# A change to a kernel

A Trainium2 kernel in raw Bass. Each change is traced through the code before it is run; then its result is given, and at the end why.

## The inputs

The reference program's inputs, by name, type and shape:

~~~text
x: float32 [32, 64, 256]
ctx_2048: float32 [32, 64, 256]
mask_BxS2_bf1: bool [32, 64]
L0_attn_wq: float32 [256, 256]
L0_attn_bq: float32 [256]
L0_attn_wk: float32 [256, 256]
L0_attn_bk: float32 [256]
L0_attn_wv: float32 [256, 256]
L0_attn_bv: float32 [256]
L0_attn_wo: float32 [256, 256]
L0_attn_bo: float32 [256]
L0_xattn_Wq: float32 [256, 256]
L0_xattn_Wk: float32 [256, 64]
L0_xattn_Wv: float32 [256, 64]
L0_xattn_Wo: float32 [256, 256]
L0_ffn_gate_w: float32 [8, 256]
L0_ffn_w_gate: float32 [8, 256, 176]
L0_ffn_w_up: float32 [8, 256, 176]
L0_ffn_w_down: float32 [8, 176, 256]
L0_ffn_shgate_w: float32 [256]
L0_ffn_shw_gate: float32 [256, 352]
L0_ffn_shw_up: float32 [256, 352]
L0_ffn_shw_down: float32 [352, 256]
~~~

## The kernel

This version passes the check below. Parts that the changes do not touch are left out, as marked.

~~~python
from contextlib import ExitStack
import numpy as np
import concourse.bass as bass
from concourse import mybir
F32 = mybir.dt.float32
U32 = mybir.dt.uint32
I32 = mybir.dt.int32
U8 = mybir.dt.uint8
BF16 = mybir.dt.bfloat16
F32R = mybir.dt.float32r
ALU = mybir.AluOpType
ACT = mybir.ActivationFunctionType
AX = mybir.AxisListType
P = 128
B, S, D = 32, 64, 256
TILES = B * S // P
KC = D // P
HEADS, DH = 16, 16
GROUPS = 4
SEQS = P // S
HALF = HEADS // 2
NE, H = 8, 176
HC = H // 2
HS = 352
HS_LAST = HS - 2 * P
ROUTE = NE + 1
SLOT_TILES = 2 * TILES + NE - 1
SPARE = SLOT_TILES * P + 2
REGION = B * S + P
ZERO_ROW = NE * REGION
# ... lines 31 to 37 stand in the diff
CHOICE_COLS = sum(CHOICE_PARTS.values())
W_GU = 0
W_DOWN = W_GU + NE * KC * 2 * H
W_SHGATE = W_DOWN + NE * 2 * D
W_SHUP = W_SHGATE + KC * HS
W_SHDOWN = W_SHUP + KC * HS
W_END = W_SHDOWN + 3 * D
FIRST_SPLIT = 1
W_PARTS = 14
WARM_UP = 7
W_PART = -(-W_END // (2 * W_PARTS)) * 2
W_ALL = W_PART * W_PARTS
STEADY = range(6, TILES - 2)
LN_EPS = 1e-5
DEN_EPS = 1e-8
BIG = float(np.finfo(np.float32).max)
def wait(eng, sem, count):
    if isinstance(count, int) and count <= 0:
        return
    eng.wait_ge(sem, count)
def has(t, ahead):
    return not isinstance(t, int) or 0 <= t + ahead < TILES
def splits(t):
    return not isinstance(t, int) or 0 <= t - FIRST_SPLIT < W_PARTS
def attention_iterations(eng, body, last, before_0, before_1):
    for t in range(-1, STEADY.start):
        if t == 0:
            before_0()
        if t == 1:
            before_1()
        body(t, t % 2)
    with eng.Fori(0, len(STEADY) // 2) as pair:
        t = STEADY.start + 2 * pair
        body(t, 0)
        body(t + 1, 1)
    for t in range(STEADY.stop, last):
        body(t, t % 2)
def spread(ap, axis, n):
    shape = list(ap.shape)
    shape[axis] = n
    return ap.broadcast_to(shape)
def build(nc, a, out):
    with ExitStack() as ctx:
        def sb(name, shape, dt=F32):
            return ctx.enter_context(nc.sbuf_tensor(name, shape, dt))
        def sem(name):
            return ctx.enter_context(nc.semaphore(name))
        ident = sb("ident", [P, P])
        neg_half = sb("neg_half", [P, 1])
        eps = sb("eps", [P, 1])
        early = sb("early", [P, 1])
        minus_one = sb("minus_one", [P, 1])
        quarter = sb("quarter", [P, 1])
        out_rows = sb("out_rows", [P, TILES])
        spare_rows = sb("spare_rows", [P, SLOT_TILES])
        rev8 = sb("rev8", [P, NE])
        not_first = [sb(f"not_first{b}", [P, NE, n + 1]) for b, (_, n) in enumerate(BATCHES)]
        iota_slot = sb("iota_slot", [P, SLOT_TILES])
        base = sb("base", [P, NE])
        base_tile = sb("base_tile", [P, NE])
        region_row = sb("region_row", [P, NE])
        ones8 = sb("ones8", [P, NE])
        before_b = sb("before_b", [P, P], BF16)
        ones_b = sb("ones_b", [P, P], BF16)
        zeros = sb("zeros", [P, ROW])
        w_hi = sb("w_hi", [P, W_ALL], F32R)
        w_lo = sb("w_lo", [P, W_ALL], F32R)
        x_all = sb("x_all", [P, TILES, D])
        st3 = sb("st3", [P, 6])
        mv3 = sb("mv3", [P, 2])
        neg_mean3 = sb("neg_mean3", [P, 1])
        ve3 = sb("ve3", [P, 1])
        rs3 = sb("rs3", [P, TILES])
        nb3 = sb("nb3", [P, TILES])
        xn3 = sb("xn3", [P, D])
        x_send = sb("x_send", [P, TILES, ROW])
        lg = sb("lg", [P, TILES, NE + 1])
        lgs = sb("lgs", [P, TILES, NE])
        pe8 = sb("pe8", [P, TILES, NE])
        psum8 = sb("psum8", [P, TILES])
        hot = sb("hot", [P, 2, TILES, NE])
        tops = sb("tops", [P, 2, TILES])
        choice1 = sb("choice1", [P, CHOICE_COLS * BATCHES[1][1]])
        count1 = sb("count1", [P, NE * (2 * BATCHES[1][1] + 1)])
        hot_b = sb("hot_b", [P, 2, TILES * NE], BF16)
        upto = [sb(f"upto{b}", [P, NE, n + 1]) for b, (_, n) in enumerate(BATCHES)]
# ... lines 124 to 233 left out
        names = """x_first x_second x_rest w_kv b_kv w_q w_cross const_in ident_in heads_in mask_in ctx_in0 ctx_in1 w_out consts_v consts_p early_exp
# ... lines 235 to 243 left out
            s_xT_mm s_xh_ready s_xl_ready s_gate_mm s_up_mm
            s_th_ready s_gg_ready s_h_ready hT_mm s_hh_ready s_hl_ready s_down_mm x3_ready
            xs_in0 xs_in1 xs_in2 xs_in3
            e_xT_mm e_xh_ready e_xl_ready gu_mm e_th_ready e_gg_ready e_h_ready e_hT_mm e_hh_ready e_hl_ready
# ... lines 248 to 250 left out
        sm = {n: sem(n) for n in names.split()}
# ... lines 252 to 261 left out
        def _(sp):
# ... lines 263 to 286 left out
            for b in range(len(BATCHES)):
# ... lines 288 to 323 left out
            sp.wait_ge(sm["sent0"], 2 * 16 * BATCHES[0][1])
# ... lines 325 to 332 left out
            sp.wait_ge(sm["sent1"], 2 * 16 * BATCHES[1][1])
# ... lines 334 to 354 left out
        def _(pool):
# ... lines 356 to 359 left out
                pool.wait_ge(mv_sem, n)
                nc.gpsimd.tensor_tensor(ve, mv, eps[:, :], ALU.add).then_inc(ve_sem, 1)
                pool.wait_ge(ve_sem, n)
                nc.gpsimd.tensor_tensor(rs, ve, neg_half[:, :], ALU.pow).then_inc(rs_sem, 1)
            def rstd1(t):
                wait(pool, sm["ln1_done"], t)
                rstd(mv1[:, 1:2], st1[:, 0:1], rs1[:, :], sm["ln1_mv"], sm["ln1_ve"], sm["ln1_rs"], t + 1)
            def rstd2(t):
                wait(pool, sm["ln2_done"], t)
                rstd(mv2[:, 1:2], st2[:, 0:1], rs2[:, :], sm["ln2_mv"], sm["ln2_ve"], sm["ln2_rs"], t + 1)
            def rstd3(t):
                wait(pool, sm["ln3_rs"], t)
                rstd(mv3[:, 1:2], ve3[:, :], rs3[:, bass.ds(t, 1)], sm["ln3_mv"], sm["ln3_ve"], sm["ln3_rs"], t + 1)
                pool.wait_ge(sm["neg_mean_ready"], t + 1)
                pool.wait_ge(sm["ln3_rs"], t + 1)
                nc.gpsimd.tensor_tensor(nb3[:, bass.ds(t, 1)], neg_mean3[:, :], rs3[:, bass.ds(t, 1)], ALU.mult).then_inc(sm["ln3_nb"], 1)
            def add_bo(t):
                pool.wait_ge(sm["ln1_done"], t + 1)
                xt = x_all[:, bass.ds(t, 1), :].rearrange("p t d -> p (t d)")
                nc.gpsimd.tensor_tensor(xt, xt, bo[:, :], ALU.add).then_inc(sm["xbo_ready"], 1)
            def score_bias(t):
                wait(pool, sm["sc_ready"], t)
                ko = spread(key_off[:, bass.ds(t, 1), :], 1, HEADS)
                nc.gpsimd.tensor_tensor(bias_t[:, :].rearrange("p (h k) -> p h k", h=HEADS),
                                        alibi[:, :].rearrange("p (h k) -> p h k", h=HEADS), ko,
                                        ALU.add).then_inc(sm["bias_ready"], 1)
            def subtract_max(t):
                pool.wait_ge(sm["smax_ready"], t + 1)
                v = sc[:, :].rearrange("p (h k) -> p h k", h=HEADS)
                nc.gpsimd.tensor_tensor(v, v, spread(smax[:, :].rearrange("p (h o) -> p h o", o=1), 2, S),
                                        ALU.subtract).then_inc(sm["sub_ready"], 1)
            def split_low(c, half):
                pool.wait_ge(sm["w_hi_ready"], c + 1)
                cols = bass.ds(c * W_PART, W_PART)
                nc.gpsimd.tensor_tensor(w_lo[:, cols], w_stage[:, half, :], w_hi[:, cols].bitcast(F32),
                                        ALU.subtract).then_inc(sm["w_lo_ready"], 1)
            def row_ids():
                pool.wait_ge(sm["const_in"], 16 * W_CONST)
                nc.gpsimd.tensor_copy(x_send[:, :, D:D + 1].rearrange("p t o -> p (t o)"), out_rows[:, :]).then_inc(sm["ids_ready"], 1)
                nc.gpsimd.memset(x_send[:, :, D + 2:D + 3], 1.0).then_inc(sm["ids_ready"], 1)
            def send(t, b):
                pool.wait_ge(sm["pos_ready"], b + 1)
                pool.wait_ge(sm["fields_ready"], b + 1)
                pool.wait_ge(sm["ids_ready"], 2)
                pool.wait_ge(sm["row_ready"], t + 1)
                for r in range(2):
                    nc.gpsimd.indirect_dma_start(
                        out=xs_d[:, :], out_offset=bass.IndirectOffsetOnAxis(ap=pos[:, t, r:r + 1], axis=0),
                        in_=x_send[:, t, :], in_offset=None).then_inc(sm[f"sent{b}"], 16)
            def body(t, q):
                if has(t, -2):
                    subtract_max(t - 2)
                if has(t, 0):
                    add_bo(t)
                if has(t, -1):
                    score_bias(t - 1)
                if has(t, -3):
                    rstd3(t - 3)
                if has(t, 0):
                    rstd2(t)
                if has(t, 2):
                    rstd1(t + 2)
                if splits(t):
                    split_low(t - FIRST_SPLIT, 1 - q)
            nc.gpsimd.memset(zeros[:, :], 0.0).then_inc(sm["zeros_ready"], 1)
            rstd1(0)
            def before_0():
                pool.wait_ge(sm["w_out"], 16 * W_OUT)
            def before_1():
                pool.wait_ge(sm["mask_in"], 16 * W_MASK)
                pool.wait_ge(sm["consts_v"], 11)
                row_ids()
            attention_iterations(pool, body, TILES, before_0, before_1)
            subtract_max(TILES - 2)
            score_bias(TILES - 1)
            rstd3(TILES - 3)
            send(0, 0)
            send(1, 0)
            subtract_max(TILES - 1)
            rstd3(TILES - 2)
# ... lines 440 to 448 stand in the diff
                alone(pool, sm["pool_passed"])
# ... lines 450 to 456 stand in the diff
                nc.gpsimd.tensor_tensor(yg[:, k, :, 0, :], yg[:, k, :, 0, :], yg[:, k, :, 1, :], ALU.add).then_inc(sm["ysum_ready"], 1)
            for k in range(PAIRS):
                sum_y(k)
        @block.tensor
        def _(pe):
            T = nc.tensor
            def transpose_x(t):
                pe.wait_ge(sm["ln1_done"], t + 1)
                wait(pe, sm["xn2T_ready"], t - 1)
                for k in range(KC):
                    mm = T.transpose(ps[:, A0, k * P:(k + 1) * P], xn1[:, k * P:(k + 1) * P], ident[:, :])
                mm.then_inc(sm["xn1T_mm"], 1)
            def project_kv(t):
                pe.wait_ge(sm["xn1T_ready"], t + 1)
                if isinstance(t, int) and t == 0:
                    pe.wait_ge(sm["w_kv"], 16 * KC)
                for k in range(KC):
                    mm = T.matmul(ps[:, A2, :], xn1T[:, k, :], wkv[:, k, :], start=(k == 0), stop=(k == KC - 1))
                mm.then_inc(sm["kv_mm"], 1)
            def project_q(t):
                if isinstance(t, int) and t == 0:
                    pe.wait_ge(sm["w_q"], 16)
                for c in range(KC):
                    for k in range(KC):
                        mm = T.matmul(ps[:, A0, (KC + c) * P:(KC + c + 1) * P], wq[:, k, c * P:(c + 1) * P], xn1T[:, k, :],
                                      start=(k == 0), stop=(k == KC - 1))
                mm.then_inc(sm["q_mm"], 1)
            def key_value(t):
                pe.wait_ge(sm["kf_ready"], t + 1)
                pe.wait_ge(sm["v_ready"], t + 1)
                wait(pe, sm["x1_ready"], t)
                alone(pe, sm["pe_passed"])
                for s in range(SEQS):
                    rows = slice(s * S, (s + 1) * S)
                    for c in range(2):
                        for j in range(4):
                            g = c * 4 + j
                            mm = T.matmul(ps[32 * j:32 * j + 32, (A2, A1)[s], c * 33:c * 33 + 33],
                                          kf[rows, g * 32:g * 32 + 32], vo[rows, g, :], start=True, stop=True)
                mm.then_inc(sm["kvs_mm"], 1)
            def query_kv(t):
                pe.wait_ge(sm["kvs_ready"], t + 1)
                pe.wait_ge(sm["qf_ready"], t + 1)
                for c in range(2):
                    for s in range(SEQS):
                        mm = T.matmul(ps[s * S:(s + 1) * S, A1, c * (P + HALF):(c + 1) * (P + HALF)],
                                      qf[:, c, s * S:(s + 1) * S], kv_bd[:, s, c, :], start=True, stop=True)
                mm.then_inc(sm["numden_mm"], 1)
            def transpose_o(t):
                pe.wait_ge(sm["o_ready"], t + 1)
                for k in range(KC):
                    mm = T.transpose(ps[:, A1, k * P:(k + 1) * P], o[:, k * P:(k + 1) * P], ident[:, :])
                mm.then_inc(sm["oT_mm"], 1)
            def project_attn(t):
                pe.wait_ge(sm["oT_ready"], t + 1)
                for k in range(KC):
                    mm = T.matmul(ps[:, A1, 0:D], oT[:, k, :], wo[:, k, :], start=(k == 0), stop=(k == KC - 1))
                mm.then_inc(sm["attn_mm"], 1)
            def transpose_x2(t):
                pe.wait_ge(sm["q1_ready"], 2 * (t + 2 if has(t, 1) else t + 1))
                pe.wait_ge(sm["ln2_done"], t + 1)
                for k in range(KC):
                    mm = T.transpose(ps[:, A0, k * P:(k + 1) * P], xn2[:, k * P:(k + 1) * P], ident[:, :])
                mm.then_inc(sm["xn2T_mm"], 1)
            def project_ctx(t, q):
                pe.wait_ge(sm[f"ctx_in{q}"], 8 * (t - q) + 16)
                wait(pe, sm["sc_ready"], t)
                for k in range(KC):
                    T.matmul(ps[:, B2, 0:P], xwk[:, k, :], ctxT[:, q, k, :], start=(k == 0), stop=(k == KC - 1))
                for s in range(SEQS):
                    for r in range(2):
                        for k in range(KC):
                            mm = T.matmul(ps[r * S:(r + 1) * S, B2, 256 + s * S:256 + (s + 1) * S],
                                          ctxT[:, q, k, s * S:(s + 1) * S], xwv[:, k, :],
                                          start=(k == 0), stop=(k == KC - 1))
                mm.then_inc(sm["ckv_mm"], 1)
            def project_q2(t):
                pe.wait_ge(sm["xn2T_ready"], t + 1)
                wait(pe, sm["xn3T_ready"], t - 2)
                for c in range(KC):
# ... lines 537 to 599 left out
            def ranks(b):
                t0, n = BATCHES[b]
                bank = RANKS[b]
                hots = slice(t0 * NE, (t0 + n) * NE)
# ... lines 604 to 684 left out
            def shared_gate_up(t, p):
                pe.wait_ge(sm["s_xl_ready"], t + 1)
                wait(pe, sm["s_h_ready"], t - 1)
                shared_half(GT + p, W_SHGATE, p, sm["s_gate_mm"])
                shared_half(UP + p, W_SHUP, p, sm["s_up_mm"])
            def drain_gate(t):
                pe.wait_ge(sm["s_xl_ready"], t + 1)
                wait(pe, sm["x3_ready"], t)
                shared_half(A1, W_SHGATE, t % 2, sm["s_gate_mm"])
# ... lines 694 to 754 left out
            for t in range(DRAIN_SHARED, EARLY_SHARED):
# ... lines 756 to 758 left out
                if t + 1 < EARLY_SHARED:
# ... lines 760 to 777 left out
            def gate_up(i, p, e):
# ... lines 779 to 783 left out
                mm.then_inc(sm["gu_mm"], 1)
# ... lines 785 to 799 left out
            pe.wait_ge(sm["s_h_ready"], EARLY_SHARED - 1)
            transpose_slots(1, 1)
            shared_down(EARLY_SHARED - 2, 0)
            transpose_sh(EARLY_SHARED - 1, 1)
            expert = {}
            for i in range(SLOT_TILES + 2):
                p = i % 2
                late = EARLY_SHARED + i - SLOT_TILES
# ... lines 808 to 816 left out
                if i == 0:
                    shared_down(EARLY_SHARED - 1, 1)
                if i == 2:
                    pe.wait_ge(sm["x3_ready"], EARLY_SHARED)
# ... lines 821 to 833 left out
            for t in range(EARLY_SHARED + 2, TILES + 2):
# ... lines 835 to 842 left out
        def _(act):
# ... lines 844 to 903 left out
            def route_exp(b):
                t0, n = BATCHES[b]
                act.wait_ge(sm["lgs_ready"], b + 1)
                A.activation(pe8[:, t0:t0 + n, :], lgs[:, t0:t0 + n, :], ACT.Exp).then_inc(sm["pe8_ready"], 1)
            def shared_gates(b):
                t0, n = BATCHES[b]
                T = slice(t0, t0 + n)
# ... lines 911 to 973 left out
            def shared_tanh(t, bank):
                act.wait_ge(sm["s_gate_mm"], t + 1)
# ... lines 976 to 982 left out
            def shared(t, first, last):
                if t < last:
                    shared_tanh(t, GT + t % 2)
                if t + 1 < last:
                    shared_x_high(t + 1, (t + 1) % 2)
                if t - 1 >= first:
                    sh_high(t - 1, (t - 1) % 2)
# ... lines 990 to 1022 left out
            for t in range(DRAIN_SHARED, EARLY_SHARED):
                shared(t, DRAIN_SHARED, EARLY_SHARED)
# ... lines 1025 to 1027 left out
            def expert_tanh(i, p):
                act.wait_ge(sm["gu_mm"], i + 1)
# ... lines 1030 to 1051 left out
            sh_high(EARLY_SHARED - 1, 1)
            for i in range(SLOT_TILES - 3):
                experts(i, i % 4, i >= 1, i >= 2, True)
            for i in range(SLOT_TILES - 3, SLOT_TILES + 2):
                late = EARLY_SHARED + i - SLOT_TILES
# ... lines 1057 to 1072 left out
            for t in range(EARLY_SHARED + 2, TILES + 1):
                shared(t, 0, TILES)
        @block.vector
        def _(v):
# ... lines 1077 to 1111 left out
            def block_diagonal(t):
                v.wait_ge(sm["kvs_mm"], t + 1)
                wait(v, sm["numden_mm"], t)
                for s in range(SEQS):
# ... lines 1116 to 1120 left out
                    last = V.tensor_tensor(kv_bd[:, s, :, P:P + HALF],
# ... lines 1122 to 1200 left out
            def tiles_of(b):
                t0, n = BATCHES[b]
                return slice(t0, t0 + n), n
            def choice(b, name):
                n, at = BATCHES[b][1], 0
# ... lines 1206 to 1236 left out
            def route_hot(b):
                t0, n = BATCHES[b]
                T, n = tiles_of(b)
                V.tensor_copy(hot_b[:, :, t0 * NE:(t0 + n) * NE], hot[:, :, T, :].rearrange("p r t e -> p r (t e)")
# ... lines 1241 to 1252 left out
            def route_rows(b):
# ... lines 1254 to 1259 left out
                start = base[:, :] if b == 0 else upto[b - 1][:, :, BATCHES[b - 1][1]:].rearrange("p e o -> p (e o)")
# ... lines 1261 to 1272 left out
            def clear_rows():
                ends = upto[1][:, :, BATCHES[1][1]:].rearrange("p e o -> p (e o)")
                V.tensor_copy(zend_i[:, :], ends[0:1, :]).then_inc(sm["ends_ready"], 1)
            def slot_counts(b):
                ends = upto[b][:, :, BATCHES[b][1]:].rearrange("p e o -> p (e o)")
# ... lines 1278 to 1384 left out
                v.wait_ge(sm["s_th_ready"], t + 1)
                V.scalar_tensor_tensor(out=s_gg[:, :], in0=s_th[:, :], scalar=1.0, in1=ps[:, gate, 0:HS],
                                       op0=ALU.add, op1=ALU.mult).then_inc(sm["s_gg_ready"], 1)
                v.wait_ge(sm["s_gg_ready"], t + 1)
                v.wait_ge(sm["s_up_mm"], t + 1)
                wait(v, sm["hT_mm"], t - 1)
                V.scalar_tensor_tensor(out=s_h[:, p, :], in0=s_gg[:, :], scalar=sg4[:, bass.ds(t, 1)], in1=ps[:, up, 0:HS],
                                       op0=ALU.mult, op1=ALU.mult).then_inc(sm["s_h_ready"], 1)
            def sh_low(t, p, bank=HT):
                v.wait_ge(sm["s_hh_ready"], t + 1)
                V.tensor_tensor(s_hl[:, p, 0:2, :].rearrange("p c t -> p (c t)"), ps[:, bank, 0:2 * P],
                                s_hh[:, p, 0:2, :].rearrange("p c t -> p (c t)").bitcast(F32), ALU.subtract)
                V.tensor_tensor(s_hl[0:HS_LAST, p, 2, :], ps[0:HS_LAST, bank, 2 * P:3 * P],
                                s_hh[0:HS_LAST, p, 2, :].bitcast(F32), ALU.subtract).then_inc(sm["s_hl_ready"], 1)
            def residual3(t, bank=DN):
                v.wait_ge(sm["s_down_mm"], t + 1)
                V.tensor_tensor(xt(t), ps[:, bank, 0:D], xt(t), ALU.add).then_inc(sm["x3_ready"], 1)
            def shared(t):
                if t < EARLY_SHARED:
                    shared_h(t, t % 2, GT + t % 2, UP + t % 2)
                if t + 1 < EARLY_SHARED:
                    shared_x_low(t + 1, (t + 1) % 2)
                if t - 1 >= DRAIN_SHARED:
                    sh_low(t - 1, (t - 1) % 2)
                if t - 2 >= DRAIN_SHARED:
                    residual3(t - 2)
            shared_x_low(0, 0)
            route_expert(0, 0)
            route_top(0, 1)
            route_expert(0, 1)
            route_hot(0)
            residual2(13)
            ln3_stats(13)
            keep_logits(12)
            negate_mean3(13)
            route_rows(0)
            scale_values(14)
            v.wait_ge(sm["sg4_ready"], 1)
            shared_h(0, 0, A1, A2)
            route_weights(0)
            sh_low(0, 0, A0)
            score_add(15)
            score_max(15)
            residual2(14)
            ln3_stats(14)
            residual3(0, A1)
            shared_x_low(1, 1)
            negate_mean3(14)
            slot_counts(0)
            keep_logits(13)
            shared_h(1, 1, A1, A2)
            full_taken()
            scale_values(15)
            sh_low(1, 1, A0)
            keep_logits(14)
            residual2(15)
            ln3_stats(15)
            negate_mean3(15)
            residual3(1, A1)
            shared_x_low(2, 0)
            slot_table(0)
            shared_h(2, 0, A1, A2)
            keep_logits(15)
            route_scores(1)
            sh_low(2, 0, A0)
            route_softmax(1)
            route_top(1, 0)
            residual3(2, A1)
            shared_x_low(3, 1)
            route_expert(1, 0)
            route_top(1, 1)
            route_expert(1, 1)
            route_hot(1)
            shared(3)
            route_weights(1)
            shared(4)
            route_rows(1)
            clear_rows()
            shared(5)
            slot_counts(1)
            v.wait_ge(sm["sg4_ready"], 2)
            shared(6)
            slot_table(1)
            shared(7)
            def slots_low(i, p):
                v.wait_ge(sm["e_xh_ready"], i + 1)
                V.tensor_tensor(xl[:, p, :, :].rearrange("p c t -> p (c t)"), ps[:, EX + p, 0:D],
                                xh[:, p, :, :].rearrange("p c t -> p (c t)").bitcast(F32), ALU.subtract).then_inc(sm["e_xl_ready"], 1)
            def gate_half(i, p):
                v.wait_ge(sm["e_th_ready"], i + 1)
                V.scalar_tensor_tensor(out=e_gg[:, p, :], in0=e_th[:, p, :], scalar=1.0, in1=ps[:, EG + p, 0:H],
                                       op0=ALU.add, op1=ALU.mult).then_inc(sm["e_gg_ready"], 1)
            def up_half(i, p):
                v.wait_ge(sm["e_gg_ready"], i + 1)
                wait(v, sm["e_hT_mm"], i - 1)
                V.scalar_tensor_tensor(out=e_h[:, p, :], in0=e_gg[:, p, :], scalar=0.5, in1=ps[:, EG + p, H:2 * H],
                                       op0=ALU.mult, op1=ALU.mult).then_inc(sm["e_h_ready"], 1)
            def h_low(i, p):
                v.wait_ge(sm["e_hh_ready"], i + 1)
                V.tensor_tensor(e_hl[:, p, :, :].rearrange("p c t -> p (c t)"), ps[0:HC, EH + p, 0:2 * P],
                                e_hh[:, p, :, :].rearrange("p c t -> p (c t)").bitcast(F32), ALU.subtract).then_inc(sm["e_hl_ready"], 1)
            def choice_of(i):
                q = i % 4
                v.wait_ge(sm[f"xs_in{q}"], 4 * (i - q) + 16)
                V.tensor_tensor(second[:, i:i + 1], xs[:, q, D + 4:D + 5], slot_rev[:, i:i + 1], ALU.not_equal
                                ).then_inc(sm["second_ready"], 1)
            def id_and_weight(i):
                q = i % 4
                v.wait_ge(sm["second_ready"], i + 1)
                V.scalar_tensor_tensor(out=id_w[:, i, :], in0=xs[:, q, D + 2:D + 4], scalar=second[:, i:i + 1], in1=xs[:, q, D:D + 2],
                                       op0=ALU.mult, op1=ALU.add).then_inc(sm["id_w_ready"], 1)
            def rows_out(i):
                v.wait_ge(sm["id_w_ready"], i + 1)
                V.tensor_tensor(out_row[:, i:i + 1], id_w[:, i, 0:1], spare_rows[:, i:i + 1], ALU.max
                                ).then_inc(sm["out_row_ready"], 1)
            def experts(i):
                p = i % 2
                gate_half(i, p)
                if i + 1 < SLOT_TILES:
                    id_and_weight(i + 1)
                up_half(i, p)
                if i + 1 < SLOT_TILES:
                    rows_out(i + 1)
                if i >= 1:
                    h_low(i - 1, 1 - p)
                if i + 2 < SLOT_TILES:
                    slots_low(i + 2, p)
                    choice_of(i + 2)
            slots_low(0, 0)
            choice_of(0)
            slots_low(1, 1)
            choice_of(1)
            residual3(EARLY_SHARED - 2)
            sh_low(EARLY_SHARED - 1, 1)
            id_and_weight(0)
            rows_out(0)
            experts(0)
            residual3(EARLY_SHARED - 1)
            for i in range(1, SLOT_TILES):
                experts(i)
            shared_x_low(EARLY_SHARED, 0)
            shared_h(EARLY_SHARED, 0, GT, UP)
            h_low(SLOT_TILES - 1, (SLOT_TILES - 1) % 2)
            shared_x_low(EARLY_SHARED + 1, 1)
            shared_h(EARLY_SHARED + 1, 1, GT + 1, UP + 1)
            shared_x_low(EARLY_SHARED + 2, 0)
            sh_low(EARLY_SHARED, 0)
            def combine(k):
                v.wait_ge(sm["ysum_ready"], k + 1)
                v.wait_ge(sm["x3_ready"], 2 * k + 2)
                V.tensor_tensor(x_all[:, 2 * k:2 * k + 2, :], yg[:, k, :, 0, :], x_all[:, 2 * k:2 * k + 2, :], ALU.add
                                ).then_inc(sm["comb_ready"], 1)
            combined = {12: 1, 13: 3, 14: 5, 15: 7, 17: 8}
            done = 0
            for t in range(EARLY_SHARED + 2, TILES + 2):
                if t < TILES:
                    shared_h(t, t % 2, GT + t % 2, UP + t % 2)
                if t + 1 < TILES:
                    shared_x_low(t + 1, (t + 1) % 2)
                if t - 1 < TILES:
                    sh_low(t - 1, (t - 1) % 2)
                residual3(t - 2)
                while done < combined.get(t, 0):
                    combine(done)
                    done += 1
def kernel(**inputs):
    import concourse.bacc as _bacc
# ... lines 1552 to 1573 left out
    arrays = {
# ... lines 1575 to 1585 left out
        **{f"not_first{b}": np.tile((np.arange(NE * (n + 1)) % (n + 1) > 0).astype(np.float32), (P, 1))
           for b, (_, n) in enumerate(BATCHES)},
# ... lines 1588 to 1610 left out
~~~

## The check

Each version is built for the chip and then run in the instruction-level simulator with its race detector on. The run must end, and the outputs must be finite and agree with the reference within bounds. A version can fail by a data race, a semaphore race, a deadlock, NaN or inf, wrong values, a read of memory that it has not written, or a refusal by the build. The simulator fills memory that was never written with NaN and refuses most reads of bytes that still belong to an earlier tile.

## Change 1, to the kernel above

~~~diff
--- before.py
+++ after.py
@@ -31,7 +31,7 @@
 ROW = D + 5
 BATCHES = ((0, 12), (12, 4))
 DRAIN_SHARED = 3
-EARLY_SHARED = 8
+EARLY_SHARED = 10
 FULL_SLOTS = (2 * BATCHES[0][1] * P - NE * (P - 1) + P - 1) // P
 PAIRS = TILES // 2
 CHOICE_PARTS = {"nmx": 1, "prec": 1, "prob": NE, "is_top": NE, "top_e": 1, "gap": 11, "sum": 1, "w_second": 1}
@@ -440,9 +440,9 @@
             send(2, 0)
             send(3, 0)
             rstd3(TILES - 1)
-            for b, (t0, n) in enumerate(BATCHES):
-                for t in range(max(t0, 4), t0 + n):
-                    send(t, b)
+            for t in range(4, BATCHES[0][1]):
+                pool.wait_ge(sm["s_gate_mm"], t - 1)
+                send(t, 0)
             def scatter_out(i, q):
                 pool.wait_ge(sm["out_row_ready"], i + 1)
                 pool.wait_ge(sm["e_y_ready"], i + 1)
@@ -450,7 +450,12 @@
                 nc.gpsimd.indirect_dma_start(
                     out=y_d[:, :], out_offset=bass.IndirectOffsetOnAxis(ap=out_row[:, i:i + 1], axis=0),
                     in_=e_y[:, q, :], in_offset=None).then_inc(sm[f"ys_out{q}"], 16)
-            for i in range(SLOT_TILES):
+            for n, t in enumerate(range(BATCHES[1][0], TILES)):
+                pool.wait_ge(sm["gu_mm"], n + 1)
+                send(t, 1)
+                if n >= 1:
+                    scatter_out(n - 1, (n - 1) % 4)
+            for i in range(BATCHES[1][1] - 1, SLOT_TILES):
                 scatter_out(i, i % 4)
             def sum_y(k):
                 pool.wait_ge(sm[f"y_in{k}"], 16)
~~~

### Trace

1. Hunks in order.
 - `EARLY_SHARED = 8` becomes 10. It sets loop bounds on the tensor, scalar and vector queues, the indices of `residual3`, `sh_low` and `sh_high` around the experts, and `late`. The semaphores reached include `s_xl_ready`, `s_gate_mm`, `s_h_ready`, `s_hl_ready`, `s_down_mm` and `x3_ready`.
 - On the GpSimd queue, sends of tiles 4..11 each gain `pool.wait_ge(sm["s_gate_mm"], t - 1)`; `sent0` is their counter.
 - Sends of tiles 12..15 move among the scatters, each behind `pool.wait_ge(sm["gu_mm"], n + 1)`; `scatter_out(0..2)` are interleaved and the rest start at 3. No buffer, shape or bank index is new in these two hunks.

2. Scatter order and counts. n = 0 sends 12; n = 1 sends 13 and scatters 0; n = 2 sends 14 and scatters 1; n = 3 sends 15 and scatters 2. The later loop starts at `BATCHES[1][1] - 1` = 3 and ends at 38, as SLOT_TILES = 2·16 + 7 = 39. Every slot is scattered once with q = i % 4, so that bookkeeping agrees.

3. Can the `gu_mm` wait close a cycle through `sent1`? The sync queue waits `sent0` for 2·16·12 = 384, and only later `sent1` for 2·16·4 = 128. FULL_SLOTS = (3072 − 1016 + 127) // 128 = 17. The name suggests that 17 slot tiles can be loaded before `sent1`, which would cover gate_up 0..3. Lines 325 to 332 and the loads around them are left out, so which slots follow each wait is not printed. This one stays open, and the verdict need not rest on it.

4. Sends of batch 0: values. t = 4 waits `s_gate_mm` ≥ 3; t = 8 waits ≥ 7; t = 11 waits ≥ 10. Each `drain_gate(t)` or `shared_gate_up(t, p)` passes the semaphore to `shared_half`, and its consumer `shared_tanh(t)` waits `t + 1`, so one increment belongs to one tile. The value 10 therefore belongs to tile 9's gate matmul. With EARLY_SHARED = 10, tile 9 is the last early tile on the tensor queue: `for t in range(DRAIN_SHARED, EARLY_SHARED)` runs 3..9. So the count looks reachable, provided that tile 9's inputs come.

5. Who supplies tile 9's inputs? `shared_gate_up` begins `pe.wait_ge(sm["s_xl_ready"], t + 1)`, which is 10 for tile 9. The producer is `shared_x_low` on the vector queue, whose body is left out; by its name and its uses it raises this semaphore once per tile. The printed vector calls before the experts are `shared_x_low(0, 0)`, `(1, 1)`, `(2, 0)`, `(3, 1)`, then those inside `shared(t)`, which calls `shared_x_low(t + 1, ...)` when `t + 1 < EARLY_SHARED`.

6. The vector schedule has no loop over EARLY_SHARED. It lists `shared(3)`, `shared(4)`, `shared(5)`, `shared(6)`, `shared(7)` by hand, and the next executed calls, after the function definitions, are `slots_low(0, 0)` and `choice_of(0)`. The diff leaves these lines alone. With the bound at 8 this list is exactly 3..EARLY_SHARED−1; with 10, `shared(8)` and `shared(9)` are missing.

7. Run it with 10.
 - `shared(3)`: h 3, x_low 4, sh_low 2 is skipped as 2 < DRAIN_SHARED, residual3(1) skipped.
 - `shared(5)`: h 5, x_low 6, sh_low 4, residual3(3).
 - `shared(7)`: h 7, x_low 8 (newly enabled, 8 < 10), sh_low 6, residual3(5).

 After it `s_xl_ready` stands at 9, `s_h_ready` at 8, `s_hl_ready` at 7 and `x3_ready` at 6. The tensor and scalar queues can provide x_low 8's input, since their own bounds now reach tile 8.

8. Then the vector queue reaches `slots_low(0, 0)`, which waits `e_xh_ready` ≥ 1. Can that arrive? It is raised for slot tile 0, whose rows come from `xs_d`. Even if `slots_low` passed, `choice_of(0)` waits `xs_in0` ≥ 16, the load of those rows. The sync queue gates on `sent0` ≥ 384, printed before the batch's loads; the exact load lines are left out, but a load of sent rows can only be meant after it.

9. Does `sent0` reach 384? It needs all 24 sends of tiles 0..11. `send(11, 0)` sits behind `s_gate_mm` ≥ 10, hence tile 9's gate matmul, hence `s_xl_ready` ≥ 10, hence `shared_x_low(9)`. On the vector queue the only calls that can make it are in `shared(8)`, which is absent. Later calls are `shared_x_low(EARLY_SHARED, 0)` and beyond, tiles 10 and up, all after the experts. So `send(11, 0)` stalls and `sent0` stops at 2·16·11 = 352.

10. A second chain without the GpSimd queue, as a check on step 8's hidden loads. Suppose that the slots' data did arrive. The vector queue goes on to `residual3(EARLY_SHARED - 2)` = `residual3(8)`, which waits `s_down_mm` ≥ 9. Tile 7's down product needs the low half from `sh_low(7)`; printed calls made before that point are 0, 1, 2 and 3..6. Tile 8 would also need `shared_h(8)`, never called. The body of `shared_down` is left out, but its operand `s_hl` and semaphore `s_hl_ready` have no other printed producer. So that path stops too.

11. What do the tensor and scalar queues do meanwhile? The tensor queue reaches `pe.wait_ge(sm["s_h_ready"], EARLY_SHARED - 1)`, that is 9, before the expert loop, while `s_h_ready` is 8. If it gets that far it stops there. This wait is printed in full and stands before `transpose_slots(1, 1)` and before the expert loop. The only later raises of `s_h_ready` on the vector queue follow all the experts, which need that very loop's `gu_mm`. This closes the cycle with printed lines alone: vector waits on experts, experts wait on `s_h_ready` 9, and 9 needs the vector queue to move on.

12. Does anything make the fault show as something milder? The engines each run their own stream and meet only through semaphores, as the Trainium skill's page on the big picture states. No queue skips a wait, so none can overtake the stall. Reads of stale `s_h` or skipped `x_all` updates lie beyond blocked waits and are not met.

13. Remaining places. `shared` and `drain` parity is kept as 8 and 10 are both even. `combined` has keys 12, 13, 14, 15 and 17, and the last vector loop now runs 12..17, so all eight combines still occur; this is moot. No operand or allocation changed, so a refusal over space or legality has no visible cause.

14. Weighing. The certain fault is the hand-written vector list that ends at `shared(7)` while the tensor and scalar loops and the new `s_gate_mm` ≥ 10 wait assume tiles 8 and 9. It blocks on every schedule, before any output is written. The open question of step 3 could at worst add another hang. The forecast is a deadlock.

Verdict before the run: it deadlocks (chance of passing: 3 in 100).

### Result

The version deadlocked.

~~~text
DeadlockException: Deadlock detected!
simulate(): machine quiescent with 17 timeline(s) still parked — deadlock:
  core 0 I-135: parked on SemWait { wait: SyncWait { sync_type: semaphore, id: 203, ant_name: Some("sent0"), wait_mode: sem_ge_imm, wait_value: Some(384), wait_reg: None }, receive_overhead_ns: 0 }
  core 0 I-1375: parked on SemWait { wait: SyncWait { sync_type: semaphore, id: 208, ant_name: Some("s_gate_mm"), wait_mode: sem_ge_imm, wait_value: Some(10), wait_reg: None }, receive_overhead_ns: 8 }
  core 0 I-3341: parked on SemWait { wait: SyncWait { sync_type: semaphore, id: 207, ant_name: Some("s_xl_ready"), wait_mode: sem_ge_imm, wait_value: Some(10), wait_reg: None }, receive_overhead_ns: 12 }
  core 0 I-6865: parked on SemWait { wait: SyncWait { sync_type: semaphore, id: 208, ant_name: Some("s_gate_mm"), wait_mode: sem_ge_imm, wait_value: Some(10), wait_reg: None }, receive_overhead_ns: 4 }
  core 0 I-8511: parked on SemWait { wait: SyncWait { sync_type: semaphore, id: 223, ant_name: Some("e_xh_ready"), wait_mode: sem_ge_imm, wait_value: Some(1), wait_reg: None }, receive_overhead_ns: 7 }
[cut]
~~~

## Trying a fix

Steps 5, 6 and 9 found it: `EARLY_SHARED = 10` leaves the vector list ending at `shared(7)`, so I-3341 lacks `s_xl_ready` 10, I-1375 and I-6865 lack `s_gate_mm` 10, and I-135 lacks `sent0` 384. `e_xh_ready` follows; the list is cut. The missing calls must be supplied.

~~~diff
--- before.py
+++ after.py
@@ -1472,4 +1472,6 @@
             slot_table(1)
             shared(7)
+            shared(8)
+            shared(9)
             def slots_low(i, p):
                 v.wait_ge(sm["e_xh_ready"], i + 1)
~~~

`shared(8)` makes `shared_x_low(9, 1)`, so `s_xl_ready` reaches 10 and `send(11, 0)` can go. `shared(9)` ends with `sh_low(8, 0)` and `residual3(7)`, which `residual3(8)` and `sh_low(9, 1)` continue without a gap, and `s_h_ready` passes 9. The remaining risk is the one that step 3 left open: if the left-out loads need `sent1` before the fourth `gate_up`, a second deadlock shows. `FULL_SLOTS` of 17 makes that unlikely. Chance of passing: 82 in 100.

The patched version passed the check.

The run confirms that `shared(8)` and `shared(9)` cure the deadlock in the simulator; the patched version was not run on a chip. No part of the change is given up, and the calls add only the work that the other queues already expected. The risk over `sent1` did not show. The forecast's reading of the loads rested on left-out lines. The list is still written by hand, so another value of `EARLY_SHARED` would need it edited again; a loop from 7 up to `EARLY_SHARED` would make these calls follow a larger constant, though later calls such as `sh_low(EARLY_SHARED - 1, 1)` still assume that it is even.

## Why change 1 failed

The rule comes from the code: a wait needs an increment that does not lie behind that same wait. Before the change, the hand-written vector list ended at `shared(7)`, which is `EARLY_SHARED - 1` for the old value of 8, so it matched the loops of the other queues. A chip would hang too: the Trainium skill's page on debugging hangs names unsatisfiable semaphore waits as a usual cause; not run there.

The trace in hindsight. The forecast was right. Step 6 decided it, by noting that the vector list ends at `shared(7)` and that the diff leaves it alone; steps 7 and 9 gave the counts. Its opening words, that the vector schedule has no loop over `EARLY_SHARED`, hold only for the early tiles: the last vector loop starts at `EARLY_SHARED + 2`, as step 13 uses.

Step 11 claimed too much in closing its cycle "with printed lines alone": the lines that raise `e_th_ready`, on which the vector queue's experts wait, are left out. Its `s_h_ready` ≥ 9 wait was conditional, and the message shows a wait on `s_xl_ready` 10, which the tensor queue meets earlier.

Step 8 rested on left-out load lines, and step 10 on the left-out body of `shared_down`; the message confirms the stops at `sent0` 384 and `e_xh_ready` 1. Step 3's doubt over `gu_mm` and `sent1` is settled for the simulator: the patched version keeps those lines and passes.

To carry over. When a constant that bounds per-tile loops on several queues is raised, check each queue for the same stage written out by hand, and count whether every new wait value still has its increment ahead of the waits that depend on it.
